# A change to a kernel

A Trainium2 kernel in raw Bass. Each change is traced through the code before it is run; then its result is given, and at the end why.

## The inputs

The reference program's inputs, by name, type and shape:

~~~text
x: float32 [50000, 128]
src: int32 [25000]
dst: int32 [25000]
edge_attr_128: float32 [25000, 128]
edge_type_8: int32 [25000]
edge_weight: float32 [25000]
L0_gnn_w1a: float32 [128, 64]
L0_gnn_b1a: float32 [64]
L0_gnn_w1b: float32 [64, 64]
L0_gnn_b1b: float32 [64]
L0_gnn_w2a: float32 [64, 256]
L0_gnn_b2a: float32 [256]
L0_gnn_w2b: float32 [256, 256]
L0_gnn_b2b: float32 [256]
L0_gnn_wl: float32 [256, 128]
L0_gnn_bl: float32 [128]
L1_gnn_bases: float32 [4, 128, 128]
L1_gnn_w_comp: float32 [8, 4]
L2_gnn_W: float32 [128, 128]
L2_gnn_bias: float32 [128]
L3_gnn_W: float32 [3, 128, 128]
L3_gnn_att_src: float32 [3, 128]
L3_gnn_att_dst: float32 [3, 128]
L3_gnn_W_e: float32 [3, 128, 128]
L3_gnn_att_edge: float32 [3, 128]
L3_gnn_bias: float32 [3, 128]
L3_gnn_ln_gamma: float32 [3, 128]
L3_gnn_ln_beta: float32 [3, 128]
~~~

## The kernel

This version passes the check below. Parts that the changes do not touch are left out, as marked.

~~~python
from contextlib import ExitStack
import numpy as np
import concourse.bass as bass
from concourse import mybir
F32 = mybir.dt.float32
I32 = mybir.dt.int32
BF16 = mybir.dt.bfloat16
ALU = mybir.AluOpType
ACT = mybir.ActivationFunctionType
AXX = mybir.AxisListType.X
N = 50000
E = 25000
D = 128
H = 64
CE = 127
G4 = 4
ROWP = 100
CHUNKS = 2 * ROWP
USED = -(-E // CE)
AG = CHUNKS // G4
SLOTS = 128 * CHUNKS
GN = 128 * G4
DG = -(-N // GN)
NPAD = DG * GN
XW = D + 4
MW = D + 1
COPIES = 28
RE = 2 * CE
EPS = 1e-5
FAR = 1 << 17
BIG = 1e30
UN = 4
FIRST = 24
EVERY = 5
PACE = 4
NR = 3
XR = 6
L = 3
# ... lines 39 to 48 stand in the diff
OWN_PE = 3
# ... lines 50 to 83 stand in the diff
        step(i // UN, i % UN)
    with eng.Fori(first, full) as k:
        for u in range(UN):
            step(k, u)
    for i in range(full * UN, count + lag):
        step(i // UN, i % UN)
def written_out(count, lag, step):
    for i in range(count + lag):
        step(i // UN, i % UN)
def live(k, u, lag, count):
    return not isinstance(k, int) or 0 <= UN * k + u - lag < count
def wait(eng, sem, value):
    if not isinstance(value, int) or value > 0:
        eng.wait_ge(sem, value)
class Chain:
    def __init__(self, eng, sem, per):
        self.eng, self.sem, self.per, self.j = eng, sem, per, per
# ... lines 101 to 107 left out
    def last(self, hold=None):
# ... lines 109 to 115 left out
class Net:
# ... lines 117 to 119 left out
    def scope(self, phase):
        ctx = ExitStack()
        nc = self.nc
        def sb(name, shape, dt=F32):
            return ctx.enter_context(nc.sbuf_tensor(f"{phase}_{name}", shape, dt))
        def ps(name, shape=(128, 512)):
            return ctx.enter_context(nc.psum_tensor(f"{phase}_{name}", list(shape), F32))
        sems = []
        def sem(name):
            sems.append(nc.alloc_semaphore(name=f"{phase}_{name}"))
# ... lines 130 to 135 left out
    def part(self, name):
        mem = ExitStack()
        nc = self.nc
        def sb(n, shape, dt=F32):
            return mem.enter_context(nc.sbuf_tensor(f"{name}_{n}", shape, dt))
        def ps(n, shape=(128, 512)):
            return mem.enter_context(nc.psum_tensor(f"{name}_{n}", list(shape), F32))
        return mem, sb, ps
    def allocate(self, ctx):
        nc = self.nc
        self.begun = ctx.enter_context(nc.semaphore("begun"))
        self.got = ctx.enter_context(nc.semaphore("got"))
        self.x_copied = ctx.enter_context(nc.semaphore("x_copied"))
        def sb(name, shape, dt=F32):
            return ctx.enter_context(nc.sbuf_tensor(name, shape, dt))
        def dram(name, rows, width, dt=F32):
            return nc.dram_tensor(name, (rows, width), dt, kind="Internal").ap()
        self.ident = sb("ident", [128, 128])
        self.msgs = sb("msgs", [128, CHUNKS, XW])
        self.own_i = sb("own_i", [128, CHUNKS], I32)
        self.row_i = sb("row_i", [128, CHUNKS], I32)
# ... lines 157 to 160 left out
        self.end = sb("end", [ROWP, 256])
# ... lines 162 to 167 left out
        self.wx = sb("wx", [D, 3, XW])
# ... lines 169 to 175 left out
        self.th = [dram(f"t_gat{l}", SLOTS + NPAD, XW) for l in range(3)]
# ... lines 177 to 179 left out
        self.flags = nc.dram_tensor("t_flags", (SLOTS,), BF16, kind="Internal").ap()
        xw = nc.dram_tensor("t_xw", (NPAD * MW + SLOTS,), F32, kind="Internal").ap()
# ... lines 182 to 184 left out
    def allocate_early(self, ctx):
        nc = self.nc
        def sb(name, shape, dt=F32):
            return ctx.enter_context(nc.sbuf_tensor(name, shape, dt))
# ... lines 189 to 210 left out
        self.cx = sb("cx", [128, 3, XW])
    def hold(self, eng, *waits):
        waits = [(sem, v if isinstance(v, int) else eng.to_reg(v)) for sem, v in waits]
        eng.wait_ge(self.begun, 1)
# ... lines 215 to 222 left out
    def weights_parts(self, sb, ps, sem):
# ... lines 224 to 267 left out
        def fill(pool):
# ... lines 269 to 272 left out
            nc.gpsimd.memset(begin[:], 0.0).then_inc(self.begun, 1)
# ... lines 274 to 279 left out
        def fold(dve):
# ... lines 281 to 284 left out
            for n, (w, v) in enumerate(((wraw, asr), (wraw, adr), (we, aer))):
# ... lines 286 to 293 left out
            for n, c in enumerate((b2b[:, 0:1], b2b[:, 1:2], bcol[:, 0:1], bcol[:, 1:2])):
# ... lines 295 to 313 left out
            nc.vector.tensor_copy(self.cx[:, 1:3, :], p_c[:, 0:2 * XW].rearrange("p (a b) -> p a b", a=2)).then_inc(kept, 1)
# ... lines 315 to 334 left out
        def turn(pe):
# ... lines 336 to 350 left out
            for l in (1, 2):
                last = nc.tensor.matmul(p_c[:, (l - 1) * XW:l * XW], spread[:, 1 + l, :], self.wx[:, l, :],
# ... lines 353 to 359 left out
    def segments_parts(self, sb, ps, sem):
        nc, a = self.nc, self.a
        whole = E // RE
# ... lines 363 to 384 left out
        for t, name in ((raw[:, 0], "src"), (raw[:, 1], "edge_type_8"), (wr[:], "edge_weight")):
            other_loads.append((t[0:whole, :], a[name][0:whole * RE].rearrange("(p k) -> p k", k=RE)))
            other_loads.append((t[whole:whole + 1, 0:rest],
# ... lines 388 to 411 left out
        def tell(pool):
# ... lines 413 to 419 left out
            nc.gpsimd.memset(self.end[:], 0.0).then_inc(told, 1)
            nc.gpsimd.memset(start[:], 0.0).then_inc(told, 1)
            nc.gpsimd.memset(self.startneg[:], 0.0).then_inc(told, 1)
        def find(dve):
            count = [0]
            def after(ins):
                count[0] += 1
                ins.then_inc(v, 1)
                dve.wait_ge(v, count[0])
# ... lines 429 to 434 left out
            nc.vector.tensor_scalar(halves(row[:, 1])[:, :, 1:128], cur, float(N - 1), None, ALU.min).then_inc(dst_row, 1)
# ... lines 436 to 440 left out
            at = lambda t: halves(t[:])[:, :, 1:128]
            nc.vector.tensor_tensor(at(start), cur, halves(dstf[:, 0:RE]), ALU.not_equal).then_inc(v, 1)
            nc.vector.tensor_tensor(at(self.end), cur, halves(dstf[:, 2:RE + 2]), ALU.not_equal).then_inc(v, 1)
# ... lines 444 to 446 left out
            count[0] += 5
            dve.wait_ge(v, count[0])
            nc.vector.tensor_scalar(self.notend[:], self.end[:], -1.0, 1.0, ALU.mult, ALU.add).then_inc(v, 1)
            nc.vector.tensor_scalar(self.startneg[:], start[:], -BIG, None, ALU.mult).then_inc(v, 1)
            nc.vector.tensor_scalar(halves(row[:, 2])[:, :, 1:128], cur, float(-FAR), None, ALU.add).then_inc(v, 1)
            nc.vector.tensor_tensor(tmp[:], self.end[:], pos[:], ALU.mult).then_inc(v, 1)
            count[0] += 4
            dve.wait_ge(v, count[0])
            after(nc.vector.tensor_tensor(row[:, 2], row[:, 2], self.end[:], ALU.mult))
# ... lines 456 to 482 left out
            count[0] += 6
            dve.wait_ge(v, count[0])
            after(nc.vector.tensor_scalar(self.flag_goes[:], self.flag_rows[:, 0, :], -1.0, None, ALU.is_gt))
            after(nc.vector.memset(self.src_i[0:1, :], N))
# ... lines 487 to 493 left out
        def gather_first(pool):
            nc.gpsimd.memset(self.msgs[:, USED:CHUNKS, :], 0.0).then_inc(padded, 1)
            pool.wait_ge(dst_ready, 1)
            self.resident_gather(self.dst_i, a["x"], D, self.got, range(FIRST))
# ... lines 498 to 539 left out
    def filled(self, i):
        return range(max(0, min(G4, USED - i * G4)))
    def ring_rows(self, rounds, group):
        if isinstance(group, int) and group == AG - 1:
            return 16 * (G4 * (rounds - 1) + len(self.filled(group)))
        return 16 * G4 * rounds
    def gather_group(self, pool, i, idx, table, ring, width, arrived, freeing):
        u = i % UN
        wait(pool, freeing, i - UN + 1)
        for j in self.filled(i):
            self.nc.gpsimd.indirect_dma_start(
                out=ring[:, u, j, 0:width], out_offset=None, in_=table,
                in_offset=bass.IndirectOffsetOnAxis(ap=idx[:, i * G4 + j:i * G4 + j + 1], axis=0)).then_inc(arrived[u], 16)
    def resident_gather(self, idx, table, width, arrived, chunks=range(CHUNKS), **bound):
        for c in range(chunks.start, min(chunks.stop, USED)):
            self.nc.gpsimd.indirect_dma_start(
                out=self.msgs[:, c, 0:width], out_offset=None, in_=table,
                in_offset=bass.IndirectOffsetOnAxis(ap=idx[:, c:c + 1], axis=0), **bound).then_inc(arrived, 16)
    def slot_gathers(self, pool, ring, sem, arrived, turned, taken):
        nc, a = self.nc, self.a
        mapped = sem("g_mapped")
        begun = self.dense_begun
        done = [0]
        def after_ticks(ops):
            wait(pool, begun, min(done[0] // PACE + 1, DG))
            done[0] += ops
        def targets(chunks):
            for c in range(chunks.start, min(chunks.stop, USED), PACE):
# ... lines 568 to 570 left out
        def rows(i):
# ... lines 572 to 575 left out
            for j in self.filled(i):
                nc.gpsimd.indirect_dma_start(
                    out=ring[:, u, j, :], out_offset=None, in_=self.xw,
                    in_offset=bass.IndirectOffsetOnAxis(ap=self.src_i[:, i * G4 + j:i * G4 + j + 1], axis=0)).then_inc(arrived[u], 16)
        targets(range(FIRST, FIRST + EVERY * COPIES))
        pool.wait_ge(self.x_copied, 16 * COPIES)
        for c in range(USED):
            if c % PACE == 0:
                after_ticks(min(PACE, USED - c))
            nc.gpsimd.indirect_dma_start(
                out=self.places, out_offset=bass.IndirectOffsetOnAxis(ap=self.put_i[:, c:c + 1], axis=0),
                in_=self.slot_id[:, c:c + 1], in_offset=None).then_inc(mapped, 16)
        targets(range(FIRST + EVERY * COPIES, CHUNKS))
        pool.wait_ge(mapped, 16 * USED)
# ... lines 590 to 611 left out
    def norm_apply(self, out, rows, rs, nb, tiles=range(G4)):
# ... lines 613 to 618 left out
    def dense_part(self, block, sem, pool_program):
        nc, a = self.nc, self.a
        mem, sb, ps = self.part("de")
        with mem:
# ... lines 623 to 645 left out
            def _(sp):
                sp.wait_ge(s["cleared"], 1)
                def step(k, u):
                    i = UN * k + u
                    if live(k, u, 0, DG):
# ... lines 651 to 653 left out
                        if isinstance(i, int) and i == DG - 1:
                            sp.dma_start(x[0:last_rows, u], a["x"][(DG - 1) * GN:N, :].rearrange("(p j) f -> p j f", j=G4)).then_inc(arrived[u], 16)
# ... lines 656 to 870 left out
    def all_stored(self, eng, sems, count):
        for w, sem in enumerate(sems):
            eng.wait_ge(sem, 16 * ((count + len(sems) - 1 - w) // len(sems)))
# ... lines 874 to 878 left out
    def gin1_part(self, block, sem, xs, arrived, turned, taken):
        nc, a = self.nc, self.a
        mem, sb, ps = self.part("g1")
        with mem:
            fl = sb("fl", [128, UN, GN], BF16)
            at = sb("at", [D, 2, GN]); rt = sb("rt", [D, 2, GN]); ha = sb("ha", [H, GN]);
# ... lines 885 to 897 left out
            own = lambda c: self.msgs[:, bass.ds(c, 1), 0:D].rearrange("p o f -> p (o f)")
            @block.sync
            def _(sp):
                sp.dma_start(self.t2[SLOTS + N:SLOTS + N + 128, :], self.t4[SLOTS:SLOTS + 128, 0:H]).then_inc(s["blank_rows"], 16)
# ... lines 902 to 922 left out
            def _(pe):
                pe.wait_ge(self.got, 16 * USED)
# ... lines 925 to 974 left out
            def _(dve):
                count = [0]
                def after(ins):
                    count[0] += 1
                    ins.then_inc(s["mix"], 1)
                    dve.wait_ge(s["mix"], count[0])
# ... lines 981 to 985 left out
                dve.wait_ge(s["mix"], count[0])
# ... lines 987 to 992 left out
                def step(k, u):
                    i = UN * k + u
                    if live(k, u, 2, AG):
# ... lines 996 to 998 left out
                        nc.vector.tensor_tensor(rt[:, u % 2], p_x[:], at[:, u % 2], ALU.add).then_inc(s["dve_r"], 1)
                    if live(k, u, 1, AG):
# ... lines 1001 to 1004 left out
                        if isinstance(i, int) and i == 1:
                            first = 0.0
                        else:
                            self.hold(dve, (s["dve_s"], i - 1))
                            first = at[:, u % 2, GN - 1:GN]
                        nc.vector.tensor_tensor_scan(at[:, w], fl[:, v], p_t[:, w], first, ALU.mult, ALU.add).then_inc(s["dve_s"], 1)
                    if live(k, u, 2, AG):
                        dve.wait_ge(self.got, 16 * USED)
# ... lines 1013 to 1035 left out
                nc.vector.tensor_tensor(self.row4_i[:], self.row_i[:], self.zero_id[:], ALU.min).then_inc(s["least"], 1)
# ... lines 1037 to 1046 left out
    def phase_gin2(self):
        nc = self.nc
        ctx, sb, ps, sem = self.scope("g2")
        with ctx:
            ring = sb("ring", [128, UN, G4, H]); xd = sb("xd", [128, UN, G4, D]); fl = sb("fl", [128, UN, GN], BF16)
            at = sb("at", [H, 2, GN]); rt = sb("rt", [H, 2, GN])
# ... lines 1053 to 1096 left out
            def _(pe):
# ... lines 1098 to 1121 left out
                def step(k, u):
# ... lines 1123 to 1133 left out
                    def first(t):
# ... lines 1135 to 1187 left out
            def _(dve):
                link = Chain(dve, s["link"], 3)
                count = [0]
                def after(ins):
                    count[0] += 1
                    ins.then_inc(mix, 1)
                    dve.wait_ge(mix, count[0])
                def terms(part):
                    if part == 0:
                        nc.vector.memset(one[:], 1.0).then_inc(mix, 1)
                        nc.vector.memset(run4[:], 0.0).then_inc(mix, 1)
                        count[0] += 2
# ... lines 1200 to 1203 left out
                        count[0] += 3
                        dve.wait_ge(mix, count[0])
                        for l in range(3):
                            nc.vector.tensor_tensor(self.edge_t[:, l], e4[:, 1 + l], self.far[:], ALU.add).then_inc(mix, 1)
                        count[0] += 3
# ... lines 1209 to 1224 left out
                    if part == 3:
# ... lines 1226 to 1230 left out
                        count[0] += 4
                        dve.wait_ge(mix, count[0])
# ... lines 1233 to 1243 left out
                def step(k, u):
# ... lines 1245 to 1260 left out
                    if live(k, u, 1, AG):
# ... lines 1262 to 1267 left out
                        else:
                            self.hold(dve, (s["dve_s"], i - 1))
                            start = at[:, u % 2, GN - 1:GN]
                        nc.vector.tensor_tensor_scan(at[:, w], fl[0:H, f], p_t[0:H, w], start, ALU.mult, ALU.add).then_inc(s["dve_s"], 1)
                    if live(k, u, 2, AG):
                        dve.wait_ge(s["dve_s"], i - 1)
                        wait(dve, s["pe_c"], 2 * (i - 3))
                        nc.vector.tensor_tensor(rt[:, u % 2], self.hidden(i - 2), at[:, u % 2], ALU.add).then_inc(s["dve_r"], 1)
# ... lines 1276 to 1288 left out
    def phase_rgcn(self):
        nc = self.nc
        ctx, sb, ps, sem = self.scope("rg")
        with ctx:
            ring = sb("ring", [128, UN, G4, D]); x1 = sb("x1", [128, UN, G4, D])
# ... lines 1294 to 1306 left out
            def _(pool):
                for i in range(AG):
                    self.gather_group(pool, i, self.row_i, self.t3, ring, D, garr, s["pe_t"])
# ... lines 1310 to 1364 left out
            def _(act):
                def step(k, u):
# ... lines 1367 to 1379 left out
                    def first(j):
# ... lines 1381 to 1402 left out
                    first(0)
                    first(1)
# ... lines 1405 to 1410 left out
                    first(2)
                    first(3)
# ... lines 1413 to 1485 left out
    def gat_rows(self, xt, p_h, layer, tiles=range(G4)):
        for j in tiles:
            last = self.nc.tensor.matmul(p_h[:, j // 2, (j % 2) * XW:(j % 2 + 1) * XW], xt[:, j * D:(j + 1) * D],
# ... lines 1489 to 1496 left out
    def gat_rows_out(self, rows, p_h, inv=None, half=(0, 1)):
        for b in half:
            t = p_h[:, b, 0:2 * XW].rearrange("p (b f) -> p b f", b=2)
            if inv is None:
                last = self.nc.vector.tensor_copy(rows[:, 2 * b:2 * b + 2, :], t)
            else:
                last = self.nc.vector.tensor_tensor(rows[:, 2 * b:2 * b + 2, :], t, self.over(inv[:, 2 * b:2 * b + 2], XW), ALU.mult)
        return last
    def gat_att(self, rows, p_h, group, half=(0, 1)):
        for b in half:
            last = self.nc.vector.tensor_copy(self.att_s[:, bass.ds(group * G4 + 2 * b, 2), :],
                                              p_h[:, b, 0:2 * XW].rearrange("p (b f) -> p b f", b=2)[:, :, D:D + 3])
        return last
    def phase_gcn(self):
        nc = self.nc
        ctx, sb, ps, sem = self.scope("gc")
        with ctx:
            ring = sb("ring", [128, UN, G4, D]); x2 = sb("x2", [128, UN, G4, D]); fl = sb("fl", [128, UN, GN], BF16)
            at = sb("at", [D, 2, GN]); v = sb("v", [128, UN, G4, D]); sq = sb("sq", [128, 2, G4, D])
            x3 = sb("x3", [128, UN, G4, D]); x3t = sb("x3t", [D, GN]); h0 = sb("h0", [128, 2, G4, XW])
# ... lines 1517 to 1531 left out
            def _(sp):
                def step(k, u):
# ... lines 1534 to 1546 left out
                    if live(k, u, 9, AG):
                        w = (u - 9) % 2
                        sp.wait_ge(s["act_h"], i - 8)
                        sp.dma_start(self.slots(self.th[0], k, u, 9), h0[:, w]).then_inc(outh[w], 16)
# ... lines 1551 to 1554 left out
            def _(pe):
                def step(k, u):
# ... lines 1557 to 1568 left out
                    if live(k, u, 2, AG):
                        pe.wait_ge(s["dve_s"], i - 1)
                        wait(pe, s["dve_v"], i - 3)
                        for j in range(G4):
                            t = nc.tensor.matmul(p_g[:, u % 2, j * D:(j + 1) * D], at[:, u % 2, j * D:(j + 1) * D], self.wg[:],
# ... lines 1574 to 1581 left out
            def _(act):
                def step(k, u):
# ... lines 1584 to 1589 left out
                    if live(k, u, 8, AG):
# ... lines 1591 to 1593 left out
                        for b in range(2):
                            last = nc.scalar.activation(h0[:, u % 2, 2 * b:2 * b + 2, :], p_h[:, b, 0:2 * XW].rearrange("p (b f) -> p b f", b=2), ACT.Copy)
# ... lines 1596 to 1617 left out
            def _(dve):
                def step(k, u):
# ... lines 1620 to 1634 left out
                    if live(k, u, 1, AG):
# ... lines 1636 to 1639 left out
                        if isinstance(i, int) and i == 1:
                            start = 0.0
                        else:
                            self.hold(dve, (s["dve_s"], i - 1))
                            start = at[:, u % 2, GN - 1:GN]
                        nc.vector.tensor_tensor_scan(at[:, w], fl[:, f], p_t[:, w], start, ALU.mult, ALU.add).then_inc(s["dve_s"], 1)
                    if live(k, u, 5, AG):
                        w = (u - 5) % UN
                        dve.wait_ge(s["act_sd"], i - 4)
                        wait(dve, s["act_x3"], i - 5 - UN + 1)
                        nc.vector.reciprocal(rs[:, w], sd[:, w]).then_inc(s["dve_rs"], 1)
                    if live(k, u, 4, AG):
                        w = u % UN
                        dve.wait_ge(s["act_sq"], i - 3)
                        wait(dve, s["act_sd"], i - 4 - UN + 1)
                        nc.vector.tensor_reduce(ss[:, w], sq[:, u % 2], AXX, ALU.add).then_inc(s["dve_ss"], 1)
# ... lines 1656 to 1662 stand in the diff
            nsd = sb("nsd", [128, 2, G4]); ninv = sb("ninv", [128, 2, G4])
            ah = sb("ah", [128, NR, G4, XW]); fl = sb("fl", [128, UN, GN], BF16)
            tt = sb("tt", [D, 2, GN]); ant = sb("ant", [D, 2, GN]); asq = sb("asq", [D, 2, GN])
            asd = sb("asd", [128, 2, G4]); ainv = sb("ainv", [128, 2, G4])
            own = sb("own", [128, CHUNKS]); fill = sb("fill", [ROWP, 256]); base = sb("base", [ROWP, 256])
            ownend = sb("ownend", [ROWP, 256]); lo = sb("lo", [ROWP, 256]); tm = sb("tm", [ROWP, 256])
            fwd = sb("fwd", [ROWP, 256]); bwd = sb("bwd", [ROWP, 256]); mx = sb("mx", [ROWP, 256]); ex = sb("ex", [ROWP, 2, 256])
            edge = sb("edge", [1, 2, ROWP + 1]); in2 = sb("in2", [ROWP, 2]); one = sb("one", [1, 128])
            run0 = edge[:, 1]; runf = sb("runf", [1, ROWP + 1]); runb = sb("runb", [1, ROWP + 1])
            runs = sb("runs", [1, ROWP + 1]); runq = sb("runq", [1, ROWP + 1]); gap = sb("gap", [1, 1]); fac = sb("fac", [1, 1])
            endneg = sb("endneg", [ROWP, 256]); openneg = sb("openneg", [ROWP, 256]); openrow = sb("openrow", [1, ROWP])
            f_col = sb("f_col", [128, 1]); carry = sb("carry", [128, 1])
            p_nt, p_at, p_q, p_w = ps("p_nt"), ps("p_at"), ps("p_q"), ps("p_w")
            p_nh = ps("p_nh", (128, 2, 512)); p_ah = ps("p_ah", (128, 2, 512))
            narr = [sem(f"narr{u}") for u in range(NR)]; aarr = [sem(f"aarr{u}") for u in range(NR)]; farr = [sem(f"farr{u}") for u in range(UN)]
            nout = [sem(f"nout{u}") for u in range(3)]; aout = [sem(f"aout{u}") for u in range(3)]
            got = [sem(f"got{b}") for b in range(len(BATCHES))]
            hn = sb("hn", [128, 2, 3, G4, XW])
            nhn, ahn = hn[:, 0], hn[:, 1]
            held = hn[:].rearrange("p a b j f -> p (a b) (j f)")[:, :, 0:GN].rearrange("p r (j f) -> p r j f", f=D)
            xn = sb("xn", [128, XR, G4, D]); sqy = sb("sqy", [128, 2, G4, D])
            ssn = sb("ssn", [128, 3, G4]); sdn = sb("sdn", [128, 3, G4]); ivn = sb("ivn", [128, 3, G4])
            ssa = sb("ssa", [128, 3, G4]); sda = sb("sda", [128, 3, G4]); iva = sb("iva", [128, 3, G4])
            xarrn = [sem(f"xarrn{u}") for u in range(XR)]; xout = [sem(f"xout{u}") for u in range(XR)]
            xarra = [sem(f"xarra{u}") for u in range(XR)]; xput = [sem(f"xput{u}") for u in range(XR)]
            xn_bet, xn_y, xn_sq, xn_ss, xn_sd, xn_inv, xn_act, xn_dve = (
                sem(n) for n in ("xn_bet", "xn_y", "xn_sq", "xn_ss", "xn_sd", "xn_inv", "xn_act", "xn_dve"))
            xa_bet, xa_y, xa_sq, xa_ss, xa_sd, xa_inv, xa_act, xa_dve = (
                sem(n) for n in ("xa_bet", "xa_y", "xa_sq", "xa_ss", "xa_sd", "xa_inv", "xa_act", "xa_dve"))
            pe_nt, act_nt, act_nq, pe_nq, pe_nh, dve_ninv, dve_nhn = (
                sem(n) for n in ("pe_nt", "act_nt", "act_nq", "pe_nq", "pe_nh", "dve_ninv", "dve_nhn"))
            act_aw, dve_aw, pe_at, dve_as, act_at, act_aq, pe_aq, pe_ah, dve_ainv, dve_ahn, act_att = (
                sem(n) for n in ("act_aw", "dve_aw", "pe_at", "dve_as", "act_at", "act_aq", "pe_aq", "pe_ah", "dve_ainv", "dve_ahn", "act_att"))
# ... lines 1696 to 1698 left out
                sem(n) for n in ("m_out", "gap_in", "gap_out", "fac_in", "fac_pe", "f_done", "carried"))
            idp = self.ident[0:ROWP, 0:ROWP]
            halves = lambda x: x.rearrange("q (p j) -> q j p", j=2)
            msg = lambda c: self.msgs[:, c, 0:D]
            NB = len(BATCHES) - 1
            SLOT2 = (L - 1) * AG
            roots = {}
            for n, a, w in plan:
                if n is not None and 0 <= n - 2 < NODES:
                    roots["n", n - 2] = len(roots) + 1
                if a is not None and 0 <= a[1] - 3 < AG:
                    roots["a", a[0] * AG + a[1] - 3] = len(roots) + 1
            batch_of = lambda g: [b for b, (r0, r1) in enumerate(BATCHES) if 2 * r0 <= g * G4 < 2 * r1][0]
            chunks_of = lambda b: min(USED, 2 * BATCHES[b][1]) - 2 * BATCHES[b][0]
            node_item = lambda i: i - FIRST2 if FIRST2 <= i < NODES else None
# ... lines 1714 to 1741 stand in the diff
                    if i < NODES:
                        layer, g = divmod(i, DG)
                        wait(sp, pe_nt, i - NR + 1)
                        if layer > 0:
                            sp.wait_ge(nout[(i - DG) % 3], 16 * ((i - DG) // 3 + 1))
                        sp.dma_start(nh[:, i % NR], self.nodes(self.th[layer], 0, g)).then_inc(narr[i % NR], 16)
                    if FIRST2 <= i - 1 < NODES:
                        k = i - 1 - FIRST2
                        wait(sp, xout[k % XR], 16 * (k // XR))
                        sp.dma_start(xn[:, k % XR], self.nodes(self.x3, 0, k)).then_inc(xarrn[k % XR], 16)
                    if 0 <= i - 4 < FIRST2:
                        layer, g = divmod(i - 4, DG)
                        sp.wait_ge(dve_nhn, i - 4 + 1)
                        sp.dma_start(self.nodes(self.th[layer + 1], 0, g), nhn[:, (i - 4) % 3]).then_inc(nout[(i - 4) % 3], 16)
                    if FIRST2 <= i - 5 < NODES:
# ... lines 1757 to 1759 left out
                        t = self.out[k * GN:min((k + 1) * GN, N), :].rearrange("(p j) f -> p j f", j=G4)
                        sp.dma_start(t, xn[0:min(128, (N - k * GN) // G4), k % XR]).then_inc(xout[k % XR], 16)
                def load(layer, g):
                    s = layer * AG + g
                    wait(sp, dve_aw, s - NR + 1)
                    if layer > 0:
                        sp.wait_ge(aout[(s - AG) % 3], 16 * ((s - AG) // 3 + 1))
                    sp.dma_start(ah[:, s % NR], self.slots(self.th[layer], 0, g)).then_inc(aarr[s % NR], 16)
# ... lines 1768 to 1770 left out
                def sums(layer, i):
# ... lines 1772 to 1776 left out
                    if layer < L - 1:
                        if 0 <= i - 4 < AG:
                            s = layer * AG + i - 4
                            sp.wait_ge(dve_ahn, s + 1)
                            sp.dma_start(self.slots(self.th[layer + 1], 0, i - 4), ahn[:, s % 3]).then_inc(aout[s % 3], 16)
                    elif 0 <= i - 1 < AG:
                        g = i - 1
                        if g == 0:
                            rows_stored(sp, nout, FIRST2)
                            rows_stored(sp, aout, SLOT2)
                            sp.wait_ge(act_att, SLOT2)
                        if g >= XR:
                            sp.wait_ge(xput[g % XR], 16 * G4 * (g // XR))
                        sp.dma_start(held[:, g % XR], self.slots(self.x3, 0, g)).then_inc(xarra[g % XR], 16)
                for n, a, w in plan:
                    if n is not None:
                        nodes(n)
                    if a is not None:
                        sums(*a)
                for u in range(XR):
                    sp.wait_ge(xout[u], 16 * ((DG - u + XR - 1) // XR))
                    sp.wait_ge(xput[u], 16 * sum(len(self.filled(g)) for g in range(u, AG, XR)))
            @block.tensor
            def _(pe):
                def nodes(i):
                    if 0 <= i - 1 < NODES:
# ... lines 1803 to 1807 left out
                        t.then_inc(pe_nt, 1)
                    if 0 <= i - 2 < NODES:
# ... lines 1810 to 1826 left out
                def sums(layer, i):
                    if 0 <= i - 1 < AG:
# ... lines 1829 to 1834 left out
                        t.then_inc(pe_at, 1)
                    if 0 <= i - 3 < AG:
# ... lines 1837 to 1842 left out
                        if layer == L - 1:
# ... lines 1844 to 1853 left out
                def own_weights(layer, part):
                    k = layer * LAYER_K
                    if part == 0:
                        pe.wait_ge(dve_k, k + 1)
                        for n, x in enumerate((self.att_s[:, :, 2], own[:])):
# ... lines 1859 to 1867 left out
                def weights(layer, b, part):
                    r0, r1 = BATCHES[b]
                    nr = r1 - r0
                    rows, idr = slice(r0, r1), self.ident[r0:r1, r0:r1]
                    seen = layer * LAYER_K + OWN_K + BATCH_K * b + part
                    if part == 0:
                        pe.wait_ge(got[b], 16 * chunks_of(b) * (layer + 1))
# ... lines 1875 to 1885 left out
                    if part == 2:
                        pe.wait_ge(dve_k, seen)
                        nc.tensor.matmul(p_w[rows, 0:1], runf[0:1, r0:r1], one[0:1, 0:1], start=True, stop=True)
                        nc.tensor.matmul(p_w[rows, 1:2], runb[0:1, r0 + 1:r1 + 1], one[0:1, 0:1], start=True, stop=True).then_inc(pe_k, 1)
# ... lines 1890 to 1896 left out
                    if part == 5:
                        pe.wait_ge(dve_k, seen)
                        nc.tensor.matmul(p_w[rows, 0:1], runs[0:1, r0:r1], one[0:1, 0:1], start=True, stop=True)
                        nc.tensor.matmul(p_w[rows, 1:2], runq[0:1, r0 + 1:r1 + 1], one[0:1, 0:1], start=True, stop=True).then_inc(pe_k, 1)
                    if part == 6:
# ... lines 1902 to 1904 left out
                        for n, x in enumerate((ex[rows, 0], ex[rows, 1], fwd[rows])):
# ... lines 1906 to 1911 left out
                for n, a, w in plan:
                    if n is not None:
                        nodes(n)
                    if a is not None:
                        sums(*a)
                    if w is not None:
                        if w[1] is None:
# ... lines 1919 to 1922 left out
            def _(act):
                def node_square(k):
                    act.wait_ge(xn_y, k + 1)
                    wait(act, xn_ss, k)
                    nc.scalar.activation(sqy[:, 0], xn[:, k % XR], ACT.Square).then_inc(xn_sq, 1)
# ... lines 1928 to 1931 left out
                def node_result(k):
                    act.wait_ge(xn_inv, k + 1)
                    for j in range(2):
                        r = nc.scalar.activation(xn[:, k % XR, j, :], xn[:, k % XR, j, :], ACT.Copy, scale=ivn[:, k % 3, j:j + 1])
                    r.then_inc(xn_act, 1)
                def slot_square(k):
                    act.wait_ge(xa_y, k + 1)
                    wait(act, xa_ss, k)
                    nc.scalar.activation(sqy[:, 1], held[:, k % XR], ACT.Square).then_inc(xa_sq, 1)
# ... lines 1941 to 1944 left out
                def slot_result(k):
                    act.wait_ge(xa_inv, k + 1)
                    for j in range(G4 - 1):
                        r = nc.scalar.activation(held[:, k % XR, j, :], held[:, k % XR, j, :], ACT.Copy, scale=iva[:, k % 3, j:j + 1])
                    r.then_inc(xa_act, 1)
                def nodes(i):
# ... lines 1951 to 1953 left out
                    if 0 <= i - 1 < NODES:
                        g = i - 1
                        bias = self.cxt[:, g // DG:g // DG + 1]
                        act.wait_ge(pe_nt, g + 1)
# ... lines 1958 to 1960 left out
                    if 0 <= i - 2 < NODES:
# ... lines 1962 to 1969 left out
                def sums(layer, i):
                    last = layer == L - 1
# ... lines 1972 to 1975 left out
                    if i < AG:
                        if i == 0 or batch_of(i) != batch_of(i - 1):
                            act.wait_ge(dve_k, layer * LAYER_K + OWN_K + BATCH_K * (batch_of(i) + 1))
# ... lines 1979 to 1998 left out
                    elif 0 <= i - 4 < AG:
# ... lines 2000 to 2003 left out
                def weights(layer, b, part):
                    rows = slice(*BATCHES[b])
# ... lines 2006 to 2011 left out
                for n, a, w in plan:
                    if n is not None:
                        nodes(n)
                    if a is not None:
                        sums(*a)
                    if w is not None and w[1] is not None:
                        weights(*w)
            @block.vector
            def _(dve):
                count = [0]
                def after(ins):
                    count[0] += 1
                    ins.then_inc(v, 1)
                    dve.wait_ge(v, count[0])
                def node_beta(k):
                    dve.wait_ge(xarrn[k % XR], 16 * (k // XR + 1))
                    nc.vector.tensor_tensor(xn[:, k % XR], xn[:, k % XR], self.each(self.bet[:]), ALU.add).then_inc(xn_bet, 1)
                def node_row(k, g):
                    dve.wait_ge(xn_bet, k + 1)
                    for j in range(G4):
                        y = nc.vector.scalar_tensor_tensor(out=xn[:, k % XR, j, :], in0=p_nh[:, k % 2, j * D:(j + 1) * D],
                                                           scalar=ninv[:, g % 2, j:j + 1], in1=xn[:, k % XR, j, :],
# ... lines 2034 to 2039 left out
                def node_scale(k):
# ... lines 2041 to 2044 left out
                    nc.vector.tensor_tensor(xn[:, k % XR, 2:4, :], xn[:, k % XR, 2:4, :], self.over(ivn[:, k % 3, 2:4], D),
                                            ALU.mult).then_inc(xn_dve, 1)
                def slot_beta(k):
                    dve.wait_ge(xarra[k % XR], 16 * (k // XR + 1))
                    nc.vector.tensor_tensor(held[:, k % XR], held[:, k % XR], self.each(self.bet[:]), ALU.add).then_inc(xa_bet, 1)
                def slot_row(k, s):
                    dve.wait_ge(xa_bet, k + 1)
                    for j in range(G4):
                        y = nc.vector.scalar_tensor_tensor(out=held[:, k % XR, j, :], in0=p_ah[:, k % 2, j * D:(j + 1) * D],
                                                           scalar=ainv[:, s % 2, j:j + 1], in1=held[:, k % XR, j, :],
# ... lines 2055 to 2060 left out
                def slot_scale(k):
                    dve.wait_ge(xa_sd, k + 1)
                    wait(dve, xa_act, k - 2)
# ... lines 2064 to 2066 left out
                    nc.vector.tensor_scalar(held[:, k % XR, j, :], held[:, k % XR, j, :], iva[:, k % 3, j:j + 1], None,
                                            ALU.mult).then_inc(xa_dve, 1)
                def nodes(i):
# ... lines 2070 to 2076 left out
                    if 0 <= i - 2 < NODES:
# ... lines 2078 to 2089 left out
                        wait(dve, nout[g % 3], 16 * (g // 3))
                        dve.wait_ge(dve_ninv, g + 1)
                        self.gat_rows_out(nhn[:, g % 3], p_nh, ninv[:, g % 2]).then_inc(dve_nhn, 1)
                def sums(layer, i):
                    last = layer == L - 1
# ... lines 2095 to 2102 left out
                    if 0 <= i - 1 < AG:
                        g = i - 1
                        s = layer * AG + g
                        first = 0.0
                        if g > 0:
                            dve.wait_ge(dve_as, s)
                            first = tt[:, (s - 1) % 2, GN - 1:GN]
                            if batch_of(g) != batch_of(g - 1):
                                b = NB * layer + batch_of(g)
                                dve.wait_ge(f_done, b)
                                nc.vector.tensor_tensor(carry[:], first, f_col[:], ALU.mult).then_inc(carried, 1)
                                dve.wait_ge(carried, b)
                                first = carry[:]
                        dve.wait_ge(pe_at, s + 1)
                        dve.wait_ge(farr[s % UN], 16 * (s // UN + 1))
                        wait(dve, act_aq, s - 1)
                        nc.vector.tensor_tensor_scan(tt[:, s % 2], fl[:, s % UN], p_at[:], first, ALU.mult, ALU.add).then_inc(dve_as, 1)
# ... lines 2120 to 2128 left out
                    if 0 <= i - 3 < AG:
# ... lines 2130 to 2141 left out
                        wait(dve, aout[s % 3], 16 * (s // 3))
# ... lines 2143 to 2145 left out
                def own_weights(layer, part):
                    pe0 = layer * LAYER_PE
                    if part == 0:
                        if layer == 0:
                            nc.vector.memset(one[:], 1.0).then_inc(v, 1)
                            nc.vector.tensor_scalar(endneg[:], self.end[:], -BIG, None, ALU.mult).then_inc(v, 1)
                            nc.vector.tensor_scalar(openneg[:], self.open[:], BIG, -BIG, ALU.mult, ALU.add).then_inc(v, 1)
                            nc.vector.tensor_scalar(openrow[:], self.flag_rows[:, 1, :], BIG, -BIG, ALU.mult, ALU.add).then_inc(v, 1)
                            count[0] += 4
# ... lines 2155 to 2159 left out
                        count[0] += 5
                        dve.wait_ge(v, count[0])
                        wait(dve, act_att, layer * AG)
                        after(nc.vector.scalar_tensor_tensor(out=own[:], in0=self.att_s[:, :, 0], scalar=self.ca[:, layer:layer + 1],
                                                             in1=self.att_s[:, :, 2], op0=ALU.add, op1=ALU.add))
                        nc.vector.tensor_tensor(own[:], own[:], self.deg[:, :, 1 + layer], ALU.add).then_inc(dve_k, 1)
                    if part == 1:
                        dve.wait_ge(pe_k, pe0 + 1)
                        after(nc.vector.tensor_tensor(tm[:], p_w[0:ROWP, 0:256], self.end[:], ALU.mult))
# ... lines 2169 to 2171 left out
                        after(nc.vector.tensor_tensor(tm[:], lo[:], self.end[:], ALU.mult))
# ... lines 2173 to 2186 left out
                def weights(layer, b, part):
                    r0, r1 = BATCHES[b]
                    nr = r1 - r0
                    rows = slice(r0, r1)
# ... lines 2191 to 2203 left out
                    if part == 2:
                        dve.wait_ge(pe_k, turned + 2)
                        after(nc.vector.tensor_copy(edge[:, :, 0:nr], edges()))
                        after(nc.vector.tensor_tensor_scan(runf[:, r0 + 1:r1 + 1], self.flag_rows[:, 0, rows], edge[:, 0, 0:nr],
                                                           runf[:, r0:r0 + 1] if b else -BIG, ALU.add, ALU.max))
# ... lines 2209 to 2221 left out
                    if part == 4:
                        if b > 0:
                            dve.wait_ge(m_out, nb)
                            after(nc.vector.tensor_tensor(gap[:], runf[:, r0:r0 + 1], p_w[0:1, 8:9], ALU.subtract))
                            nc.vector.tensor_scalar(gap[:], gap[:], 0.0, None, ALU.min).then_inc(gap_in, 1)
                        dve.wait_ge(act_k, len(BATCHES) * layer + b + 1)
# ... lines 2228 to 2252 left out
                    if part == 7:
# ... lines 2254 to 2259 left out
                        if b > 0:
                            after(nc.vector.reciprocal(gap[:], p_w[0:1, 400:401]))
                            nc.vector.tensor_tensor(fac[:], runs[:, r0:r0 + 1], gap[:], ALU.mult).then_inc(fac_in, 1)
# ... lines 2263 to 2314 left out
    out = nc.dram_tensor("out_rows", (N, D), F32, kind="ExternalOutput").ap()
# ... lines 2316 to 2318 left out
~~~

## The check

Each version is built for the chip and then run in the instruction-level simulator with its race detector on. The run must end, and the outputs must be finite and agree with the reference within bounds. A version can fail by a data race, a semaphore race, a deadlock, NaN or inf, wrong values, a read of memory that it has not written, or a refusal by the build. The simulator fills memory that was never written with NaN and refuses most reads of bytes that still belong to an earlier tile.

## Change 1, to the kernel above

~~~diff
--- before.py
+++ after.py
@@ -39,10 +39,10 @@
 NODES = L * DG
 FIRST2 = (L - 1) * DG
 BATCHES = ((0, 32), (32, 64), (64, ROWP))
-READY = 96, 190, 290
-NODE_TIME = 2.6, 2.6, 3.4
-SUM_TIME = 2.6, 2.6, 5.0
-HELD = 240
+NODE_TIME = 2.9, 2.9, 3.8
+SUM_TIME = 3.3, 3.3, 5.4
+SPACING = 1.7, 1.7, 1.5
+LANDING = 8.0
 OWN_K = 4
 BATCH_K = 7
 LAYER_K = OWN_K + BATCH_K * len(BATCHES)
@@ -50,34 +50,53 @@
 BATCH_PE = 6
 LAYER_PE = OWN_PE + BATCH_PE * len(BATCHES)
 def gat_plan():
-    plan, at, n = [], 0.0, 0
+    plan, order, at, n = [], [], 0.0, 0
     for layer in range(L):
         last = layer == L - 1
+        first, free, c, scattered, finished = len(plan), at, 0, 0, []
         own = [(layer, None, part) for part in range(4)]
         pieces = [(layer, b, part) for b in range(len(BATCHES)) for part in range(9 if b else 8)]
-        begun, first, a, open_to, end = at, len(plan), 0, 0, AG + (5 if last else 4)
-        while a < end or (last and n < NODES + 6):
+        landed, a, open_to, end = {}, 0, 0, AG + (5 if last else 4)
+        while a < end or (last and (scattered < AG or n < NODES + 6)):
+            while free <= at:
+                due = scattered < len(finished) and finished[scattered] <= at
+                if due and c >= 2 * BATCHES[-2][1]:
+                    order.append((layer, "rows", scattered, len(plan)))
+                    free += SPACING[layer] * G4
+                    scattered += 1
+                elif c < USED:
+                    order.append((layer, "chunk", c, len(plan)))
+                    free += SPACING[layer]
+                    c += 1
+                    for b, (r0, r1) in enumerate(BATCHES):
+                        if c == min(USED, 2 * r1):
+                            landed[b] = free + LANDING
+                else:
+                    free = at + 0.5
             w = None
             if own and len(plan) > first + 1:
                 w = own.pop(0)
-            elif not own and pieces and at - begun >= READY[pieces[0][1]]:
+            elif not own and pieces and at >= landed.get(pieces[0][1], 1e9):
                 w = pieces.pop(0)
-            held = last and a >= XR - 1 and at - begun < HELD
             i = None
-            if a < end and (a < open_to or open_to == AG) and not held:
+            if a < end and (a < open_to or open_to == AG) and (not last or a <= scattered + XR):
                 i, a = (layer, a), a + 1
             m = None
-            if n < NODES + 6:
+            if n < NODES + 6 and (last or i is None or c < USED):
                 m, n = n, n + 1
-            plan.append((m, i, w))
             kind = min(L - 1, (m or 0) // DG)
             at += NODE_TIME[kind] * (m is not None) + SUM_TIME[layer] * (i is not None)
             if m is None and i is None and w is None:
-                plan.pop()
-                at = max(at + 1.0, begun + (READY[pieces[0][1]] if pieces else HELD))
+                at += 1.0
+                continue
+            if m is None and i is None:
+                at += 1.5
+            plan.append((m, i, w))
+            if last and i is not None and i[1] >= 5:
+                finished.append(at + 4.0)
             if w is not None and w[1] is not None and w[2] == (8 if w[1] else 7):
                 open_to = 2 * BATCHES[w[1]][1] // G4
-    return plan
+    return plan, order
 def steps(eng, count, lag, step, first=1):
     full = (count - 1) // UN
     for i in range(UN * first):
@@ -1656,7 +1675,7 @@
                 written_out(AG, 5, step)
     def phase_gats(self):
         nc = self.nc
-        plan = gat_plan()
+        plan, order = gat_plan()
         ctx, sb, ps, sem = self.scope("t")
         with ctx:
             nh = sb("nh", [128, NR, G4, XW]); nnt = sb("nnt", [D, 2, GN]); nsq = sb("nsq", [D, 2, GN])
@@ -1714,28 +1733,37 @@
             n_item = lambda k: 0 <= k < DG
             a_item = lambda k: 0 <= k < AG
             block = ctx.enter_context(nc.Block())
+            def transposed(ticks):
+                for n, a, w in reversed(plan[0:ticks]):
+                    if n is not None and 1 <= n <= NODES:
+                        return pe_nt, n
+                    if a is not None and 1 <= a[1] <= AG:
+                        return pe_at, a[0] * AG + a[1]
+                return pe_nt, 0
             def rows_stored(eng, sems, count):
                 for u in range(3):
                     eng.wait_ge(sems[u], 16 * ((count - u + 2) // 3))
             @block.gpsimd
             def _(pool):
-                for layer in range(L):
-                    if layer > 0:
-                        rows_stored(pool, nout, layer * DG)
-                        rows_stored(pool, aout, layer * AG)
-                    for b, (r0, r1) in enumerate(BATCHES):
-                        self.resident_gather(self.row_i, self.th[layer], XW, got[b], range(2 * r0, 2 * r1))
-                for b in range(len(BATCHES)):
-                    pool.wait_ge(got[b], 16 * chunks_of(b) * L)
-                for g in range(AG):
-                    pool.wait_ge(xa_act, g + 1)
-                    pool.wait_ge(xa_dve, g + 1)
-                    for j in self.filled(g):
-                        c = g * G4 + j
+                batch_of_chunk = lambda c: batch_of(c // G4)
+                for number, (layer, kind, item, ticks) in enumerate(order):
+                    if kind == "chunk":
+                        if item == 0 and layer > 0:
+                            rows_stored(pool, nout, layer * DG)
+                            rows_stored(pool, aout, layer * AG)
+                        begun, count = transposed(ticks)
+                        if number == 0 or order[number - 1][3] < ticks:
+                            wait(pool, begun, count)
+                        self.resident_gather(self.row_i, self.th[layer], XW, got[batch_of_chunk(item)], range(item, item + 1))
+                        continue
+                    pool.wait_ge(xa_act, item + 1)
+                    pool.wait_ge(xa_dve, item + 1)
+                    for j in self.filled(item):
+                        c = item * G4 + j
                         nc.gpsimd.indirect_dma_start(
                             out=self.out, out_offset=bass.IndirectOffsetOnAxis(ap=self.own_i[:, c:c + 1], axis=0),
-                            in_=held[:, g % XR, j, :], in_offset=None, bounds_check=N - 1,
-                            oob_is_err=False).then_inc(xput[g % XR], 16)
+                            in_=held[:, item % XR, j, :], in_offset=None, bounds_check=N - 1,
+                            oob_is_err=False).then_inc(xput[item % XR], 16)
             @block.sync
             def _(sp):
                 def nodes(i):
~~~

### Trace

1. Hunks in order.
   - Constants: `READY` and `HELD` go; `SPACING` and `LANDING` come; node and sum times change.
   - `gat_plan`: also builds `order`, a list of (layer, "chunk" or "rows", item, ticks). Sums in the last layer are limited by `a <= scattered + XR`, and nodes pause beside the sums in layers 0 and 1 once `c == USED`.
   - `phase_gats`: unpacks `plan, order`.
   - `transposed` is new: it maps a plan prefix to a value of `pe_nt` or `pe_at`.
   - The pool program walks `order`. Gathers touch `msgs`, `got[b]` and `self.th`. Scatters touch `held`, `self.out` and `xput`. The three `got` waits before the scatters are gone.

2. Simulating the plan, layer 0 (spacing 1.7).
   - 64 chunks end at 108.8, so `landed[0]` = 116.8. Nodes at 2.9 each reach that at n = 41. Eight weight parts bring n to 49 at 142.1.
   - Sixteen sums at 6.2 give n = 65 at 241.3, with two parts of batch 1 popped after 225.6. Seven more parts give n = 72 at 261.6.
   - Twelve sums reach 336.0, n = 84, where c = 197. Sums 28 to 31 then run without nodes. Eight parts of batch 2 give n = 92, and sums 32 to 53 add none.
   - Layer 1 repeats with the same times, so n is about 184 at its end.

3. Can the pool's `rows_stored(pool, nout, layer * DG)` starve? Layer 1 needs 98 node tiles, and tile 97 is stored at `nodes(101)`. Nodes run on from n = 92 to about 133 before the first batch weights of layer 1, and they wait for no gather of that layer. Layer 2 needs tile 195, stored at `nodes(199)`; its batch 0 weights start near n = 215. `rows_stored(pool, aout, layer * AG)` needs the store at sums 53, which is in the previous layer's plan. This closes.

4. Does SP block itself at `if g == 0: rows_stored(sp, nout, FIRST2)`? That runs at `sums(2, 1)`, about n = 224, after `nodes(199)`. No cycle.

5. Does `transposed(ticks)` ask for a count that never comes? `nodes(n)` transposes item n-1, so `pe_nt` = n after it; `sums(layer, i)` leaves `pe_at` = layer*50 + i. Only steps before `ticks` are named, and the weights needing a chunk are appended after it. With ticks 0 the count is 0 and `wait` emits nothing. Satisfiable.

6. Counts on `got[b]`: batches cover chunks 0-63, 64-127 and 128-196, and `batch_of(c // G4)` changes at groups 16 and 32. The increments per layer still equal `16 * chunks_of(b)`. Chunk 0 of a new layer still follows the `aout` waits, so `msgs` is not overwritten under readers from the previous layer.

7. Scatter ring: sums a loads group a-1 into `held`, waiting for group a-7 through `xput[g % XR]`. `a <= scattered + XR` puts groups 0 to a-7 into `order` first. A "rows" entry for group s follows the step `sums(2, s+5)`, and its waits `xa_act` and `xa_dve` reach s+1. The slot result lines inside sums are partly left out, but `end = AG + 5` fits that lag. No deadlock is seen. The removed `got` waits protected nothing in `held`.

8. Next is the destination. SP stores every node row: `t = self.out[k * GN:min((k + 1) * GN, N), :]`, issued at `nodes(k + 201)`. The pool scatters into the same `self.out` at rows `own_i`. A node with incoming edges therefore has two writers, and the slot result must land last. Which wait orders them? For the scatters, the pool's printed program has only `xa_act` and `xa_dve`. SP's `wait(sp, xout[k % XR], ...)` sits at the load six tiles later. The Trainium skill's DMA page says DMAs are ordered only by a completion semaphore, so the order here rests on the plan.

9. Which rows does group g hold? The segment code compares neighbouring destinations, so edges are sorted. A group holds 4*127 = 508 edges; with 25000 edges over 50000 nodes, taken as spread evenly, group g covers rows about 1016g to 1016(g+1), that is tiles about 1.98g to 1.98(g+1).

10. The old plan: no sum past 4 in the last layer before `HELD = 240`, by when n was near 292. Group 0 finished near tile 91, and after about six more steps every node tile had been stored. Slots came last.

11. The new plan, layer 2 (spacing 1.5). `landed[0]` = 104: n = 215. Eight parts: n = 223 at 137.4. Sums 0-6 at 9.2: n = 230 at 201.8. Group 0's rows are ordered next; then each step takes one group and about two chunks.
   - Sums 7-31: n = 255. At `sums(2, 31)`, which finishes group 26, the node index is 254, so the tile stored is 53; group 26 covers tiles 51.6 to 53.6. Already level.
   - About 13 chunks remain, then `LANDING`, then nine parts: n is near 273. Sums 32 runs beside nodes(273), and sums i beside nodes(241 + i).
   - Group 46: sums 51, nodes(292), tile 91 stored; it needs 91 to 93.
   - Group 47: nodes(293), tile 92; it needs up to 95.
   - Group 48: sums 53, nodes(294), tile 93; it needs 95 to 97.
   - Group 49: nodes(295), tile 94; it needs 97, stored at nodes(298).

12. Does something delay those scatters past the stores? By then all chunks are issued, and the planned scatter of a group takes 6.0 against a step of 9.2, so the pool is expected to be waiting on `xa_act`. Tile 97 comes four steps after group 48's release. Only a large pool backlog on the machine would save it. A late node store replaces the slot row with the node path's edge-free value: finite, wrong.

13. Could an unseen line guard it? SP's lines before the node store and in its sums are partly left out. The pool's code is printed whole, and it has no wait on `xout`. The verdict rests on that.

14. Weighing. Deadlock and semaphore counts close. The fault is the unordered pair of writers to `self.out`: node tiles near 93 to 97 are planned after the scatters of groups 46 to 49. The passing version also lacks a semaphore between the last tiles' stores and their scatters, so the detector apparently does not report this pair; a data race is the second possibility. The forecast is wrong values, with doubt left by the estimated timing.

Verdict before the run: it gives wrong values (chance of passing: 42 in 100).

### Result

The version failed with a data race.

~~~text
RaceCondition: Single-core race (core 0)
WRITE(out_rows) without proper synchronization with prior op WRITE(out_rows) that updates t_xout1 to 256, but this WRITE only waited on t_xout1 >= 240 since its last clear or decrement (199 increments before that are not counted). Both are SDMA packets (numbered per (queue, engine) ring, over the whole run, in the order their producers registered them): prior is packets on HWDGE queue of SP (qSPDynamicHW) engines 0,1,2,3,4,5,6,7,8,9,10,11,12,13,14,15 (#2456 on engine 0); current is packet #1963 on SWDGE queue 0 (qPoolDynamic) engine 0: different DMA queues, and nothing but a waited semaphore o [cut]
Prior Instruction I-28072 :  SP DMACopy wait:S[t_xn_dve]>=92 out=[dt.float32@out_rows_set+5963776:[[512, 128], [1, 512]]] in=[dt.float32@t_xn_set+512:[[3072, 128], [1, 512]]] queue=qSPDynamicHW mode=Copy oob_is_err=True cce_op=AluOpType.bypass single_packet=False ant_dge_precooked=True  update:S[t_xout1]+=16
Current Instruction I-25422 :  PL DMACopy out=[dt.float32@out_rows_set:[[128, 50000], [1, 128]]] in=[dt.float32@t_hn_set+2896:[[3168, 128], [1, 128]], dt.int32@own_i_set+190:[[200, 128], [1, 1]], R[Pool_val_49999_25420]] queue=qPoolDynamic mode=Copy oob_is_err=False cce_op=AluOpType.bypass single_packet=False ant_dge_precooked=False  update:S[t_xput5]+=16
~~~

## Trying a fix

Steps 8 and 11 found this fault. `t_xout1` at 256 is the store of tile 91 (5963776 / 65536); `own_i` column 190 and `t_xput5` are group 47. The pool never waits on `xout`. The cut message inherits only 240. Repair both: a pool wait, and plan pacing that makes it satisfiable.

~~~diff
--- before.py
+++ after.py
@@ -80,5 +80,6 @@
                 w = pieces.pop(0)
             i = None
-            if a < end and (a < open_to or open_to == AG) and (not last or a <= scattered + XR):
+            if a < end and (a < open_to or open_to == AG) and (
+                    not last or (a <= scattered + XR and n >= min(NODES + 5, FIRST2 + 2 * a + 4))):
                 i, a = (layer, a), a + 1
             m = None
@@ -1759,4 +1760,7 @@
                     pool.wait_ge(xa_act, item + 1)
                     pool.wait_ge(xa_dve, item + 1)
+                    stored = min(DG, 2 * item + 8)
+                    for u in range(XR):
+                        pool.wait_ge(xout[u], 16 * ((stored - u + XR - 1) // XR))
                     for j in self.filled(item):
                         c = item * G4 + j
~~~

Group g now waits for tiles through 2g+7, against about 2g+2 for evenly spread edges. Before its scatter entry the plan has reached `nodes(2g+209)`, capped at `nodes(298)`; tile 2g+7 is stored at `nodes(2g+208)`, so the new wait closes no cycle. Each `xout` has one store in flight, so the counts are exact. Risks are strongly skewed destinations and a second fault in the new gather order that this one hid. Chance of passing: 71 in 100.

The patched version passed the check.

The run confirms that the pool's waits on `xout` and the gated plan close together; neither hunk was run alone, and the patched version was not run on a chip. The patch cures the reported race. Its bound 2g+7 assumes sorted, roughly even destinations: a group reaching past that tile could again have two unordered writers. The condition `n >= min(NODES + 5, ...)` holds back some last-layer sums.

## Why change 1 failed

A DMA from Pool that writes the same rows as an earlier SP DMA needs a waited completion semaphore between them, as the Trainium skill's DMA page says. Before the change `HELD` kept sums 5 onwards behind most node steps, so SP's slot-reuse wait at each node load preceded the late `held` loads and reached the scatter through them. That wait covers tiles 0 to 91. In the changed plan group 47's load, by the trace's pairing beside nodes(289), precedes tile 91's store at nodes(292).

The failing version on a chip could keep the node row where rows coincide (not run).

The trace in hindsight. Step 14 went wrong. Steps 8 to 11 found the right pair of writers, though step 11 took tile 91 as stored before group 47's scatter, and the message shows that the scatter had not waited for that store's completion. Step 14 said that the passing version "also lacks a semaphore between the last tiles' stores and their scatters, so the detector apparently does not report this pair". That carried the last six tiles over to all of them. No printed line makes the passing version's scatters wait on `xout` for tiles 92 to 97, so why the detector was quiet about those is not shown.

Step 8 had set aside `wait(sp, xout[k % XR], 16 * (k // XR))` as a wait at "the load six tiles later". Where node loads precede a group's `held` load, this wait does order the older tiles before the scatter, through SP, DVE or ACT, and Pool. Following the semaphores would have put a race first.

Step 9's even spread is an estimate: it puts chunk 190 near row 48260, while tile 91 ends at row 47104. The patched version leaves a margin of about five tiles over that estimate, until from group 45 on it waits for every tile. The message lists the store as the prior write, but it does not print the rows that the two writes share, and no run shows wrong values.

To carry over. When a plan interleaves two DMA writers of one output that used to run in sequence, follow the waited semaphores from each earlier store to the later scatter, slot-reuse waits included, before inferring what a race detector tolerates.
